# A change to a kernel

A Trainium2 kernel in raw Bass. Each change is traced through the code before it is run; then its result is given, and at the end why.

## The inputs

The reference program's inputs, by name, type and shape:

~~~text
x: float32 [4, 512, 512]
ctx_512: float32 [4, 512, 128]
L0_xattn_W0: float32 [8, 128, 64]
L0_xattn_a_self0: float32 [8, 64]
L0_xattn_a_neigh0: float32 [8, 64]
L0_xattn_b0: float32 [8, 64]
L0_xattn_W1: float32 [8, 512, 64]
L0_xattn_a_self1: float32 [8, 64]
L0_xattn_a_neigh1: float32 [8, 64]
L0_xattn_b1: float32 [8, 64]
L0_ffn_Wr: float32 [512, 1]
L0_ffn_br: float32 [1]
L0_ffn_W1: float32 [512, 2048]
L0_ffn_b1: float32 [2048]
L0_ffn_W2: float32 [2048, 512]
L0_ffn_b2: float32 [512]
L1_xattn_Wq: float32 [2048, 512]
L1_xattn_w_kc_q: float32 [16, 128, 384]
L1_xattn_w_kc_kv: float32 [16, 128, 128]
L1_xattn_W_qr: float32 [16, 384, 64]
L1_xattn_W_kr: float32 [16, 128, 64]
L1_xattn_Wo: float32 [512, 2048]
L1_ffn_SU_ug: float32 [512]
L1_ffn_SU_dp: float32 [2048]
L1_ffn_Wscale_ug: float32 [4096]
L1_ffn_Wscale_dp: float32 [512]
L1_ffn_W_up: float32 [2048, 512]
L1_ffn_W_gate: float32 [2048, 512]
L1_ffn_W_down: float32 [512, 2048]
~~~

## The kernel

This version passes the check below. Parts that the changes do not touch are left out, as marked.

~~~python
from contextlib import ExitStack
import concourse.bass as bass
from concourse import mybir
ALU = mybir.AluOpType
ACT = mybir.ActivationFunctionType
AX = mybir.AxisListType
F32 = mybir.dt.float32
P = 128
B, N, D = 4, 512, 512
NT = N // P
T = B * NT
KD = D // P
F_IN = 128
GH, GO = 8, 64
# ... lines 15 to 18 left out
XH, XR = 16, 64
# ... lines 20 to 24 left out
def layernorm_stats(dve, act, x_res, stats, mean_var, std, rstd, sems):
    stats_done, var_done, std_done, rstd_done = sems
    def on_vector(before=lambda t: None):
        for t in range(T):
            before(t)
            dve.bn_stats(stats[:, t, :], x_res[:, t, :]).then_inc(stats_done, 1)
        dve.wait_ge(stats_done, T)
        for t in range(T):
            dve.bn_aggr(mean_var[:, t, :], stats[:, t, :]).then_inc(stats_done, 1)
        dve.wait_ge(stats_done, 2 * T)
        dve.tensor_scalar(std[:, :], mean_var[:, :, 1], LN_EPS, None, ALU.add).then_inc(var_done, 1)
        dve.wait_ge(std_done, 1)
        dve.reciprocal(rstd[:, :], std[:, :]).then_inc(rstd_done, 1)
        dve.wait_ge(rstd_done, 1)
    def on_scalar():
        act.wait_ge(var_done, 1)
        act.activation(std[:, :], std[:, :], ACT.Sqrt).then_inc(std_done, 1)
    return on_vector, on_scalar
def gat_step(nc, sem, d, x_res, ident, ident_ready, ffn_w1, ffn_w2, ffn_loaded):
    with ExitStack() as ctx:
        sb = lambda name, shape: ctx.enter_context(nc.sbuf_tensor(name, shape, F32))
        ps = lambda name, shape: ctx.enter_context(nc.psum_tensor(name, shape, F32))
        mean_var = sb("g_mean_var", [P, T, 2])
        std, rstd = sb("g_std", [P, T]), sb("g_rstd", [P, T])
# ... lines 49 to 62 left out
        NA, NE = 4, 5
        base = sb("g_base", [P, NA, N])
        expo = sb("g_expo", [P, NE, N])
        neg_max, sums, rsums = sb("g_neg_max", [P, 8]), sb("g_sums", [P, 8]), sb("g_rsums", [P, 8])
        probs_t = sb("g_probs_t", [P, 2, NT, N])
        low, high = sb("g_low", [P, N]), sb("g_high", [P, N])
        product = low
        stats = high[:, 0:T * 6].rearrange("p (t s) -> p t s", t=T)
        neigh_ps = [ps(f"g_neigh_ps{i}", [P, N]) for i in range(2)]
        relu_ps = [ps(f"g_relu_ps{i}", [P, N]) for i in range(2)]
        turn_ps = [ps(f"g_turn_ps{i}", [P, N]) for i in range(2)]
# ... lines 74 to 76 left out
        ln_sems = [sem("g_stats_done"), sem("g_var_done"), sem("g_std_done"), sem("g_rstd_done")]
# ... lines 78 to 80 left out
        relu_ready, expo_ready, exp_done = sem("g_relu_ready"), sem("g_expo_ready"), sem("g_exp_done")
        rsum_ready, probs_ready = sem("g_rsum_ready"), sem("g_probs_ready")
        turned, turn_free = sem("g_turned"), sem("g_turn_free")
# ... lines 84 to 87 left out
        TILES = GH * NT
        L_USES = 1 + NT + TILES
        USES = 2 * L_USES + NT
        assert USES % 2 == 0
        LAG = 4
# ... lines 93 to 123 left out
        def _(pe):
# ... lines 125 to 127 left out
            with pe.Fori(0, B) as b:
# ... lines 129 to 135 left out
                for layer in range(2):
# ... lines 137 to 167 left out
                    def attend(h, ks):
# ... lines 169 to 174 left out
                        half = (h % 2) * GO
# ... lines 176 to 248 left out
        def _(dve):
# ... lines 250 to 269 left out
            with dve.Fori(0, B) as b:
                M_STEPS = 2 * NT + NT + 1 + NT
                for t in range(NT):
                    dve.tensor_scalar(mask[:, t, :], x_res[:, bass.ds(b * NT + t, 1), :].rearrange("p a c -> p (a c)"),
                                      mean_var[:, bass.ds(b * NT + t, 1), 0], rstd[:, bass.ds(b * NT + t, 1)],
                                      ALU.subtract, ALU.mult).then_inc(mask_step, 1)
# ... lines 276 to 283 left out
                dve.tensor_scalar(mask_max[:, :], row_min[:, :], MASK_VAL, None, ALU.mult).then_inc(mask_step, 1)
                dve.wait_ge(mask_step, b * M_STEPS + 3 * NT + 1)
                for t in range(NT):
                    dve.tensor_scalar(mask[:, t, :], mask[:, t, :], MASK_VAL, mask_max[:, t:t + 1],
                                      ALU.mult, ALU.subtract).then_inc(mask_step, 1)
                dve.tensor_copy(ctx_t[:, :, :], ctx_in[:, bass.ds(b, 1), :]).then_inc(ctx_ready, 1)
                for layer in range(2):
                    target = [hidden_t, last_t][layer]
                    u = use_of(layer, 0)
                    dve.wait_ge(turned, b * USES + u + 1)
# ... lines 294 to 296 left out
                    dve.tensor_copy(self_neigh[:, :, :], columns).then_inc(turn_free, 1)
                    def copy(k):
                        u = use_of(layer, 1 + k)
                        dve.wait_ge(turned, b * USES + u + 1)
                        if k < NT:
                            dve.tensor_copy(feat[:, k, :], turn_ps[u % 2][:, :]).then_inc(turn_free, 1)
# ... lines 303 to 307 left out
                        dve.tensor_copy(probs_t[:, g % 2, :, t * P:(t + 1) * P],
                                        turn_ps[u % 2][:, :].rearrange("p (k n) -> p k n", k=NT)
                                        ).then_inc(turn_free, 1)
# ... lines 311 to 323 left out
                    for i in range(TILES + NT + LAG):
# ... lines 325 to 334 left out
                        if 1 <= i <= TILES:
                            j = layer * TILES + i - 1
                            dve.wait_ge(exp_done, b * 2 * TILES + j + 1)
                            dve.reciprocal(rsums[:, j % 8:j % 8 + 1], sums[:, j % 8:j % 8 + 1]).then_inc(rsum_ready, 1)
                            dve.wait_ge(rsum_ready, b * 2 * TILES + j + 1)
                            dve.tensor_scalar(expo[:, j % NE, :], expo[:, j % NE, :], rsums[:, j % 8:j % 8 + 1], None,
                                              ALU.mult).then_inc(probs_ready, 1)
# ... lines 342 to 347 left out
                for t in range(NT):
                    u = use_of(2, t)
                    dve.wait_ge(turned, b * USES + u + 1)
                    x_tile = x_res[:, bass.ds(b * NT + t, 1), :].rearrange("p a c -> p (a c)")
                    dve.tensor_tensor(x_tile, x_tile, turn_ps[u % 2][:, :], ALU.add).then_inc(turn_free, 1)
class DownButterflies:
# ... lines 354 to 369 left out
    def step(self, pool, s, n):
# ... lines 371 to 379 left out
class DownWeights:
# ... lines 381 to 383 left out
        self.turned = sb("d_turned", [P, 2, self.K, D])
# ... lines 385 to 423 left out
    def scale_out(self, pool, g):
# ... lines 425 to 429 left out
        for k in self.group(g):
            pool.wait_ge(self.signed, k + 1)
            pool.tensor_tensor(self.mixed[:, k % self.K, :], self.mixed[:, k % self.K, :], self.scale[:, :],
                               ALU.mult).then_inc(self.scaled, 1)
def routed_ffn_step(nc, sem, d, x_res, ident, ffn_w1, ffn_w2, ffn_loaded, down_mixed):
    with ExitStack() as ctx:
        sb = lambda name, shape: ctx.enter_context(nc.sbuf_tensor(name, shape, F32))
        ps = lambda name, shape: ctx.enter_context(nc.psum_tensor(name, shape, F32))
        PT = 2 * NT
        KH = DFF // P
        stats, mean_var = sb("r_stats", [P, T, 6]), sb("r_mean_var", [P, T, 2])
        std, rstd = sb("r_std", [P, T]), sb("r_rstd", [P, T])
        wr_row, b2_row = sb("r_wr_row", [P, D]), sb("r_b2_row", [P, D])
        br, b1 = sb("r_br", [P, 1]), sb("r_b1", [P, KH])
        before, not_before = sb("r_before", [P, NT, N]), sb("r_not_before", [P, NT, N])
# ... lines 445 to 453 left out
        expo, weight = sb("r_expo", [P, PT]), sb("r_weight", [P, T])
# ... lines 455 to 462 left out
        turn_ps = [ps(f"r_turn_ps{i}", [P, N]) for i in range(2)]
        hidden_ps = [ps(f"r_hidden_ps{i}", [P, N]) for i in range(2)]
        loaded = sem("r_loaded")
        ln_sems = [sem("r_stats_done"), sem("r_var_done"), sem("r_std_done"), sem("r_rstd_done")]
        y_ready, dot_done, logit_ready = sem("r_y_ready"), sem("r_dot_done"), sem("r_logit_ready")
        row_filled, row_copied, max_ready = sem("r_row_filled"), sem("r_row_copied"), sem("r_max_ready")
        exp_done, count_done, rank_ready = sem("r_exp_done"), sem("r_count_done"), sem("r_rank_ready")
        chosen, total_filled, total_step = sem("r_chosen"), sem("r_total_filled"), sem("r_total_step")
        onehot_ready, gathered, fx_copied = sem("r_onehot_ready"), sem("r_gathered"), sem("r_fx_copied")
        turned, turn_copied, y_added = sem("r_turned"), sem("r_turn_copied"), sem("r_y_added")
# ... lines 473 to 488 left out
        def _(pool):
            for pair in range(2):
                for i in range(PT):
                    pool.wait_ge(y_ready, pair * PT + i + 1)
# ... lines 493 to 498 left out
        def _(pe):
            down_weights.matmuls(pe, 0)
            pe.wait_ge(loaded, 16 * LOADS)
            for pair in range(2):
# ... lines 503 to 512 left out
                pe.matmul(total_ps[:, 0:PT], ones[:, :], expo[:, :], start=True, stop=True).then_inc(total_filled, 1)
                pe.wait_ge(onehot_ready, PT * (pair + 1))
# ... lines 515 to 521 left out
                for half in range(2):
                    if pair:
                        pe.wait_ge(turn_copied, 2 * (pair - 1) + half + 1)
# ... lines 525 to 527 left out
                    last.then_inc(turned, 1)
# ... lines 529 to 548 left out
            for tile in range(T):
                pe.wait_ge(out_ready, tile // PT + 1)
# ... lines 551 to 555 left out
        def _(act):
            layernorm_stats(None, act, x_res, stats, mean_var, std, rstd, ln_sems)[1]()
            down_weights.sign(act, 0)
            for pair in range(2):
                act.wait_ge(max_ready, pair + 1)
                act.wait_ge(logit_ready, pair + 1)
                for g in range(2):
                    act.activation(expo[:, g * NT:(g + 1) * NT], logit[:, g * NT:(g + 1) * NT], ACT.Exp,
                                   bias=neg_max[:, g:g + 1]).then_inc(exp_done, 1)
# ... lines 565 to 572 left out
        def _(dve):
            layernorm_stats(dve, None, x_res, stats, mean_var, std, rstd, ln_sems)[0]()
            dve.wait_ge(loaded, 16 * LOADS)
            for pair in range(2):
                if pair:
                    dve.wait_ge(gathered, pair)
                    dve.wait_ge(y_added, pair * PT)
                for i in range(PT):
                    tile = pair * PT + i
                    dve.tensor_scalar(y[:, i, :], x_res[:, tile, :], mean_var[:, tile, 0:1], rstd[:, tile:tile + 1],
                                      ALU.subtract, ALU.mult).then_inc(y_ready, 1)
                for i in range(PT):
                    n = pair * PT + i
                    dve.wait_ge(y_ready, n + 1)
                    if i == 0 and pair:
                        dve.wait_ge(count_done, 2 * PT * pair)
                    if i >= 2:
                        dve.wait_ge(dot_done, n - 1)
                    dve.tensor_tensor_reduce(scratch[:, i % 2, :], y[:, i, :], wr_row[:, :], 1.0, 0.0,
                                             ALU.mult, ALU.add, dots[:, i:i + 1]).then_inc(dot_done, 1)
                dve.wait_ge(dot_done, PT * (pair + 1))
                if pair:
                    dve.wait_ge(exp_done, 2 * pair)
                    dve.wait_ge(row_filled, 2 * pair)
                    dve.wait_ge(onehot_ready, PT * pair)
# ... lines 598 to 613 left out
                dve.wait_ge(count_done, 2 * PT * (pair + 1))
                dve.tensor_tensor(rank[:, :], above[:, 0, :], above[:, 1, :], ALU.add).then_inc(rank_ready, 1)
                dve.wait_ge(rank_ready, pair + 1)
                if pair:
                    dve.wait_ge(turned, 2 * pair)
# ... lines 619 to 623 left out
                dve.wait_ge(exp_done, 2 * pair + 2)
                dve.tensor_tensor(expo[:, :], expo[:, :], picked[:, :], ALU.mult).then_inc(chosen, 1)
# ... lines 626 to 631 left out
                for g in range(2):
                    at = (2 * pair + g) * NT
# ... lines 634 to 639 left out
                for half in range(2):
                    dve.wait_ge(turned, 2 * pair + half + 1)
                    at = pair * PT + half * NT
# ... lines 643 to 649 left out
            for tile in range(T):
                dve.wait_ge(scattered, tile + 1)
                dve.scalar_tensor_tensor(x_res[:, tile, :], turn_ps[tile % 2][:, :], weight[:, tile:tile + 1],
                                         x_res[:, tile, :], ALU.mult, ALU.add).then_inc(x_updated, 1)
def cross_attention_step(nc, sem, d, x_res, ident):
    with ExitStack() as outer:
        keep = lambda name, shape: outer.enter_context(nc.sbuf_tensor(name, shape, F32))
        XP = XH // 2
        q_w = keep("x_q_w", [P, KD, XH * XR])
        o_w = keep("x_o_w", [P, XH, D])
        kr_w = keep("x_kr_w", [P, XH * XR])
        kv = keep("x_kv", [P, T, F_IN])
        kv_t = keep("x_kv_t", [P, B, N])
        with ExitStack() as ctx:
            sb = lambda name, shape: ctx.enter_context(nc.sbuf_tensor(name, shape, F32))
            ps = lambda name, shape: ctx.enter_context(nc.psum_tensor(name, shape, F32))
# ... lines 666 to 669 left out
            swapped, cos, sin = sb("x_swapped", [P, T, F_IN]), sb("x_cos", [P, NT, F_IN]), sb("x_sin", [P, NT, F_IN])
# ... lines 671 to 677 left out
            block = ctx.enter_context(nc.Block())
            AP_, QP, OP = 2, KD * 2, XH
            wo_v = d["wo"]
            @block.sync
            def _(sp):
# ... lines 683 to 685 left out
                for n in range(XH // 2):
                    if n >= 2:
                        sp.wait_ge(filled, AP_ + QP + 2 * n - 2)
                    at = 2 * (n % 2)
                    sp.dma_start(wo_t[:, at:at + 2, :], wo_v[:, 2 * n:2 * n + 2, :]).then_inc(o_loaded[n % 2], 16)
            @block.gpsimd
            def _(pool):
                steps = 0
                def step(ins):
# ... lines 695 to 699 left out
                for b in range(B):
                    at = slice(b * NT, (b + 1) * NT)
                    step(pool.tensor_tensor(kv[:, at, :], kv[:, at, :], cos[:, :, :], ALU.mult))
                    step(pool.tensor_tensor(swapped[:, at, :], swapped[:, at, :], sin[:, :, :], ALU.mult))
                    step(pool.tensor_tensor(kv[:, at, :], kv[:, at, :], swapped[:, at, :], ALU.add))
                pool.wait_ge(ctx_loaded, 16 * 10)
                pool.wait_ge(tables_loaded, 32)
                for b in range(B):
                    step(pool.tensor_tensor(kv_t[:, b, :], kv_t[:, b, :], cos_t[:, :], ALU.mult))
                    step(pool.tensor_tensor(swapped_t[:, b, :], swapped_t[:, b, :], sin_t[:, :], ALU.mult))
                    step(pool.tensor_tensor(kv_t[:, b, :], kv_t[:, b, :], swapped_t[:, b, :], ALU.add))
            @block.tensor
            def _(pe):
# ... lines 713 to 718 left out
                for half in range(AP_):
                    out = begin()
                    for i in range(8):
                        h = half * 8 + i
                        for c in range(KC):
                            last = pe.matmul(out[:, i * XR:(i + 1) * XR], kcq_t[:, c, h, :], wqr[:, c, h, :],
# ... lines 725 to 729 left out
                for c in range(KD):
                    for half in range(2):
                        out = begin()
                        for i in range(8):
                            h = half * 8 + i
                            last = pe.matmul(out[:, i * XR:(i + 1) * XR], wq[:, h, c * P:(c + 1) * P],
# ... lines 736 to 739 left out
                for h in range(XH):
# ... lines 741 to 745 left out
            def _(act):
                ctx_v = d["ctx"].rearrange("b (t p) f -> p (b t) f", p=P)
                H = F_IN // 2
                ctx_t_v = d["ctx_t"].rearrange("b f n -> f b n")
                for dst, src in ((kv[:, :, :], ctx_v), (swapped[:, :, 0:H], ctx_v[:, :, H:F_IN]),
                                 (swapped[:, :, H:F_IN], ctx_v[:, :, 0:H]), (cos[:, :, :], d["cos"]),
                                 (sin[:, :, :], d["sin"]), (kr_w[:, :].rearrange("p (h r) -> p h r", h=XH),
                                                            d["wkr"]),
                                 (kv_t[:, :, :], ctx_t_v),
                                 (kckv[:, :, :], d["kckv"])):
                    act.dma_start(dst, src).then_inc(ctx_loaded, 16)
                act.dma_start(cos_t[:, :], d["cos_t"]).then_inc(tables_loaded, 16)
                act.dma_start(sin_t[:, :], d["sin_t"]).then_inc(tables_loaded, 16)
                act.wait_ge(rope_step, 3 * B)
                act.dma_start(swapped_t[0:H, :, :], ctx_t_v[H:F_IN]).then_inc(ctx_loaded, 16)
                act.dma_start(swapped_t[H:F_IN, :, :], ctx_t_v[0:H]).then_inc(ctx_loaded, 16)
            @block.vector
            def _(dve):
                use = 0
                for half in range(AP_):
                    dve.wait_ge(filled, use + 1)
                    dve.tensor_copy(latent[:, half * 8:(half + 1) * 8, :], mm_ps[use % 4][:, :].rearrange(
                        "p (h r) -> p h r", h=8)).then_inc(copied, 1)
                    use += 1
                for c in range(KD):
                    for half in range(2):
                        dve.wait_ge(filled, use + 1)
                        dve.tensor_copy(q_w[:, c, half * N:(half + 1) * N], mm_ps[use % 4][:, :]).then_inc(copied, 1)
                        use += 1
                for h in range(XH):
                    dve.wait_ge(filled, use + 1)
# ... lines 777 to 783 stand in the diff
            NE = 4
# ... lines 785 to 844 stand in the diff
                            pe.wait_ge(probs_ready, b * TILES + n + 1)
                            for c in range(NT):
# ... lines 847 to 932 stand in the diff
        sb = lambda name, shape, dt=F32: ctx.enter_context(nc.sbuf_tensor(name, shape, dt))
        ps = lambda name, shape: ctx.enter_context(nc.psum_tensor(name, shape, F32))
        stats, mean_var = sb("f_stats", [P, T, 6]), sb("f_mean_var", [P, T, 2])
        std, rstd = sb("f_std", [P, T]), sb("f_rstd", [P, T])
        hadamard, su_up = sb("f_hadamard", [P, P]), sb("f_su_up", [P, KD])
        scales = sb("f_scales", [P, 2, KF])
        scale_now = sb("f_scale_now", [P, 2, 2])
        y, y_t, half_t = sb("f_y", [P, NT, D]), sb("f_y_t", [P, KD, N]), sb("f_half_t", [P, KD, N])
        mixed = [sb("f_mixed_high", [P, B, KD, N], F32R), sb("f_mixed_low", [P, B, KD, N], F32R)]
        WCOLS = 2 * KD * P + D
        raw = sb("f_raw", [P, 2, WCOLS])
        split = [sb("f_w_high", [P, 2, WCOLS], F32R), sb("f_w_low", [P, 2, WCOLS], F32R)]
        silu, z = sb("f_silu", [P, 2, N]), sb("f_z", [P, 2, N])
        z_split = [sb("f_z_high", [P, 2, N], F32R), sb("f_z_low", [P, 2, N], F32R)]
        turn_ps = [ps(f"f_turn_ps{i}", [P, N]) for i in range(2)]
        gate_ps = [ps(f"f_gate_ps{i}", [P, N]) for i in range(2)]
        up_ps = [ps(f"f_up_ps{i}", [P, N]) for i in range(2)]
        down_ps = [ps(f"f_down_ps{i}", [P, N]) for i in range(2)]
        HIGH, LOW = 0, 1
        PRODUCTS = ((HIGH, LOW), (LOW, HIGH), (HIGH, HIGH))
        small_loaded, scales_ready = sem("f_small_loaded"), sem("f_scales_ready")
        raw_loaded = [sem("f_raw_loaded0"), sem("f_raw_loaded1")]
        w_high, w_ready = sem("f_w_high"), sem("f_w_ready")
        ln_sems = [sem("f_stats_done"), sem("f_var_done"), sem("f_std_done"), sem("f_rstd_done")]
        y_ready, turned, y_copied = sem("f_y_ready"), sem("f_turned"), sem("f_y_copied")
        mix_step, mixed_filled = sem("f_mix_step"), sem("f_mixed_filled")
        mixed_high, mixed_ready = sem("f_mixed_high"), sem("f_mixed_ready")
        gate_filled, up_filled, silu_ready = sem("f_gate_filled"), sem("f_up_filled"), sem("f_silu_ready")
        z_ready, z_high, z_low = sem("f_z_ready"), sem("f_z_high"), sem("f_z_low")
        down_filled, down_free, stored = sem("f_down_filled"), sem("f_down_free"), sem("f_stored")
        block = ctx.enter_context(nc.Block())
        LOOPS = (KF - 2) // 2
        @block.sync
        def _(sp):
# ... lines 967 to 969 left out
            def load(g, i):
# ... lines 971 to 973 left out
                ug = d["up_gate"][:, g, :] if static else d["up_gate"][:, bass.ds(g, 1), :].rearrange(
                    "p a n -> p (a n)")
                dn = d["down"][:, g, :] if static else d["down"][:, bass.ds(g, 1), :].rearrange("p a n -> p (a n)")
# ... lines 977 to 980 left out
            with sp.Fori(0, LOOPS) as i:
# ... lines 982 to 984 left out
            for b in range(B):
                sp.wait_ge(down_free, ((KF - 1) * B + b + 1) * NT + 2)
                sp.dma_start(out_v[b], x_res[:, b * NT:(b + 1) * NT, :]).then_inc(stored, 16)
            sp.wait_ge(stored, 16 * B)
        @block.gpsimd
        def _(pool):
            def weights_low(g, i):
                pool.wait_ge(w_high, 3 * g + 3)
                third = WCOLS // 3
                for n in range(3):
                    cols = slice(n * third, (n + 1) * third)
                    last = pool.tensor_tensor(split[LOW][:, i, cols], raw[:, i, cols],
                                              split[HIGH][:, i, cols].bitcast(F32), ALU.subtract)
                last.then_inc(w_ready, 1)
            def chunk(g, i, more=True):
                for b in range(B):
                    s = g * B + b
                    pool.wait_ge(z_high, s + 1)
                    pool.tensor_tensor(z_split[LOW][:, b % 2, :], z[:, b % 2, :],
                                       z_split[HIGH][:, b % 2, :].bitcast(F32), ALU.subtract).then_inc(z_low, 1)
                    if b == 2 and more:
                        weights_low(g + 1, 1 - i)
            pool.sem_inc(z_low, 2)
            weights_low(0, 0)
            chunk(0, 0)
            with pool.Fori(0, LOOPS) as i:
# ... lines 1011 to 1014 left out
        def _(pe):
            def turns(b):
                pe.wait_ge(y_ready, b * NT + NT)
                for c in range(KD):
# ... lines 1019 to 1022 left out
                    for t in range(NT):
                        last = pe.transpose(turn_ps[c % 2][:, t * P:(t + 1) * P], y[:, t, c * P:(c + 1) * P],
                                            ident[:, :])
                    last.then_inc(turned, 1)
            def mix(b):
                pe.wait_ge(mix_step, b * 4 + 4)
                for c in range(KD):
# ... lines 1030 to 1033 left out
                    pe.matmul(turn_ps[c % 2][:, :], hadamard[:, :], y_t[:, c, :], start=True, stop=True
                              ).then_inc(mixed_filled, 1)
            def up_gate(g, i, b, first=False):
# ... lines 1037 to 1041 left out
                for which, (target, filled, free) in enumerate(((gate_ps, gate_filled, silu_ready),
# ... lines 1043 to 1045 left out
                    for c in range(KD):
                        at = (which * KD + c) * P
# ... lines 1048 to 1061 left out
            pe.sem_inc(down_filled, 2 * NT)
# ... lines 1063 to 1086 left out
        def _(act):
            def weights_high(g, i, loads):
# ... lines 1089 to 1092 left out
                for n in range(3):
                    cols = slice(n * third, (n + 1) * third)
                    act.activation(split[HIGH][:, i, cols], raw[:, i, cols], ACT.Copy).then_inc(w_high, 1)
            def turned_copies(b):
                for c in range(KD):
                    act.wait_ge(turned, b * KD + c + 1)
                    act.activation(y_t[:, c, :], turn_ps[c % 2][:, :], ACT.Copy, scale=su_up[:, c:c + 1]
                                   ).then_inc(y_copied, 1)
            def mixed_highs(b):
                for c in range(KD):
                    act.wait_ge(mixed_filled, b * KD + c + 1)
                    act.activation(mixed[HIGH][:, b, c, :], turn_ps[c % 2][:, :], ACT.Copy).then_inc(mixed_high, 1)
            def hidden(g, i, b):
# ... lines 1106 to 1114 left out
                act.activation(z_split[HIGH][:, b % 2, :], z[:, b % 2, :], ACT.Copy).then_inc(z_high, 1)
            act.sem_inc(silu_ready, 2)
            weights_high(0, 0, 1)
            layernorm_stats(None, act, x_res, stats, mean_var, std, rstd, ln_sems)[1]()
# ... lines 1119 to 1140 left out
        def _(dve):
            dve.sem_inc(z_ready, 2)
            dve.sem_inc(down_free, 2)
            layernorm_stats(dve, None, x_res, stats, mean_var, std, rstd, ln_sems)[0]()
# ... lines 1145 to 1147 left out
            def normed(b):
                if b:
                    dve.wait_ge(turned, b * KD)
                for t in range(NT):
                    tile = b * NT + t
                    dve.tensor_scalar(y[:, t, :], x_res[:, tile, :], mean_var[:, tile, 0:1], rstd[:, tile:tile + 1],
                                      ALU.subtract, ALU.mult).then_inc(y_ready, 1)
            def butterflies(b):
                dve.wait_ge(y_copied, b * KD + KD)
                done = b * 4
                for step, source, target in ((1, y_t, half_t), (2, half_t, y_t)):
# ... lines 1159 to 1161 left out
                    dve.tensor_tensor(t[:, :, 1], s[:, :, 0], s[:, :, 1], ALU.subtract).then_inc(mix_step, 1)
                    done += 2
                    dve.wait_ge(mix_step, done)
            def mixed_lows(b):
                for c in range(KD):
                    dve.wait_ge(mixed_high, b * KD + c + 1)
                    dve.tensor_tensor(mixed[LOW][:, b, c, :], turn_ps[c % 2][:, :],
                                      mixed[HIGH][:, b, c, :].bitcast(F32), ALU.subtract).then_inc(mixed_ready, 1)
            def hidden(g, i, b):
# ... lines 1171 to 1179 left out
                dve.scalar_tensor_tensor(z[:, b % 2, :], up_ps[b % 2][:, :], scale_now[:, i, 1:2], silu[:, b % 2, :],
                                         ALU.mult, ALU.mult).then_inc(z_ready, 1)
# ... lines 1182 to 1213 left out
def build(nc, a, out):
    with ExitStack() as ctx:
        sem = lambda name: ctx.enter_context(nc.semaphore(name))
        x_res = ctx.enter_context(nc.sbuf_tensor("x_res", [P, T, D], F32))
        ident = ctx.enter_context(nc.sbuf_tensor("ident", [P, P], F32))
# ... lines 1219 to 1221 left out
        with ExitStack() as ffn:
# ... lines 1223 to 1225 left out
            with nc.Block() as block:
                @block.sync
                def _(sp):
                    sp.dma_start(ident[:, :], a["ident"]).then_inc(ident_ready, 16)
# ... lines 1230 to 1240 left out
        cross_attention_step(nc, sem, dict(wq=a["wq"], kcq=a["kcq"], wqr=a["wqr"],
                                           wo=a["wo"], kckv=a["kckv"], wkr=a["wkr"],
                                           ctx=a["ctx_512"], ctx_t=a["ctx_t"], cos=a["cos"], sin=a["sin"],
                                           cos_t=a["cos_t"], sin_t=a["sin_t"]), x_res, ident)
        gated_ffn_step(nc, sem, dict(up_gate=a["up_gate"], down=down_mixed, hadamard=a["hadamard"],
                                     su_up=a["su_up"], up_scale=a["up_scale"], gate_scale=a["gate_scale"]),
                       x_res, ident, out)
# ... lines 1248 to 1305 left out
~~~

## The check

Each version is built for the chip and then run in the instruction-level simulator with its race detector on. The run must end, and the outputs must be finite and agree with the reference within bounds. A version can fail by a data race, a semaphore race, a deadlock, NaN or inf, wrong values, a read of memory that it has not written, or a refusal by the build. The simulator fills memory that was never written with NaN and refuses most reads of bytes that still belong to an earlier tile. The race detector takes semaphore waits and drains, with what follows from them, as order. Queue order serves between TensorE's matmuls and transposes, except in the row-tile case below; on another engine it does not order a compute instruction's write after an earlier compute instruction's read, whatever the distance. It also counts as data races, when nothing orders them, two engines on one PSUM bank and 32-partition quadrant, reads included; two matmuls from different row tiles of one tiling mode into one bank and quadrant; and two Pool instructions in which different Q7 cores both read or both write the same 16 partitions, the cores being counted from each operand's start partition. A wait on an engine's compute instruction covers its earlier compute instructions. Most reads of SBUF or PSUM bytes last written under another tensor's name are refused, padding included.

## Change 1, to the kernel above

~~~diff
--- before.py
+++ after.py
@@ -777,7 +777,8 @@
                     dve.tensor_copy(o_w[:, h, :], mm_ps[use % 4][:, :]).then_inc(copied, 1)
                     use += 1
         with ExitStack() as ctx:
-            sb = lambda name, shape: ctx.enter_context(nc.sbuf_tensor(name, shape, F32))
+            F32R = mybir.dt.float32r
+            sb = lambda name, shape, dt=F32: ctx.enter_context(nc.sbuf_tensor(name, shape, dt))
             ps = lambda name, shape: ctx.enter_context(nc.psum_tensor(name, shape, F32))
             stats, mean_var = sb("x_stats", [P, T, 6]), sb("x_mean_var", [P, T, 2])
             std, rstd = sb("x_std", [P, T]), sb("x_rstd", [P, T])
@@ -785,60 +786,77 @@
             expo = sb("x_expo", [P, NE, N])
             y_t = sb("x_y_t", [P, KD, N])
             kv_now = sb("x_kv_now", [P, NT, F_IN])
-            k_t, q_t = sb("x_k_t", [P, XP, N]), sb("x_q_t", [P, XP, N])
+            kv_split = [sb("x_kv_high", [P, NT, F_IN], F32R), sb("x_kv_low", [P, NT, F_IN], F32R)]
+            kq_split = [sb("x_kq_high", [P, 2, 2, N], F32R), sb("x_kq_low", [P, 2, 2, N], F32R)]
             neg_max, sums, rsums = sb("x_neg_max", [P, 8]), sb("x_sums", [P, 8]), sb("x_rsums", [P, 8])
-            probs_t = sb("x_probs_t", [P, 2, NT, N])
+            probs_split = [sb("x_probs_high", [P, 2, NT, N], F32R), sb("x_probs_low", [P, 2, NT, N], F32R)]
             latent_t = sb("x_latent_t", [P, XH, N])
             score_ps = [ps(f"x_score_ps{i}", [P, N]) for i in range(2)]
             turn_ps = [ps(f"x_turn_ps{i}", [P, N]) for i in range(2)]
             latent_ps = [ps(f"x_latent_ps{i}", [P, N]) for i in range(2)]
             project_ps = [ps(f"x_project_ps{i}", [P, N]) for i in range(2)]
+            HIGH, LOW = 0, 1
+            PRODUCTS = ((HIGH, LOW), (LOW, HIGH), (HIGH, HIGH))
             ln_sems = [sem("x_stats_done"), sem("x_var_done"), sem("x_std_done"), sem("x_rstd_done")]
-            y_ready, kv_ready = sem("x_y_ready"), sem("x_kv_ready")
-            turned, turn_free = sem("x_turned"), sem("x_turn_free")
+            y_ready, kv_ready, kv_high, kv_low = sem("x_y_ready"), sem("x_kv_ready"), sem("x_kv_high"), sem("x_kv_low")
+            turned, turn_high, turn_free = sem("x_turned"), sem("x_turn_high"), sem("x_turn_free")
             projected, project_free = sem("x_projected"), sem("x_project_free")
+            kq_high = sem("x_kq_high")
             scored, max_ready, exp_done = sem("x_scored"), sem("x_max_ready"), sem("x_exp_done")
             rsum_ready, probs_ready = sem("x_rsum_ready"), sem("x_probs_ready")
             latent_filled, latent_free = sem("x_latent_filled"), sem("x_latent_free")
             TILES = XH * NT
+            PT = 2 * NT
             USES = NT + TILES
             PUSES = 2 * XP + NT
             LAG = 3
+            OUT_AT = TILES + 2 * NT
             block = ctx.enter_context(nc.Block())
             @block.tensor
             def _(pe):
-                pe.sem_inc(latent_filled, 2)
-                with pe.Fori(0, B) as b:
-                    for t in range(NT):
-                        pe.wait_ge(turn_free, b * USES + t + 1)
-                        pe.wait_ge(y_ready, b * NT + t + 1)
-                        for c in range(KD):
-                            last = pe.transpose(turn_ps[t % 2][:, c * P:(c + 1) * P], expo[:, t, c * P:(c + 1) * P],
-                                                ident[:, :])
-                        last.then_inc(turned, 1)
-                    for n in range(2 * XP):
-                        pair = n % XP
-                        cols = slice(pair * 2 * XR, (pair + 1) * 2 * XR)
-                        pe.wait_ge(project_free, b * PUSES + n + 1)
-                        if n < XP:
-                            last = pe.matmul(project_ps[n % 2][:, :], kr_w[:, cols],
-                                             kv_t[:, bass.ds(b, 1), :].rearrange("p a n -> p (a n)"),
-                                             start=True, stop=True)
-                        else:
-                            if n == XP:
-                                pe.wait_ge(turn_free, b * USES + NT + 2)
-                            for c in range(KD):
-                                last = pe.matmul(project_ps[n % 2][:, :], q_w[:, c, cols], y_t[:, c, :],
-                                                 start=(c == 0), stop=(c == KD - 1))
-                        last.then_inc(projected, 1)
-                    pe.wait_ge(project_free, b * PUSES + 2 * XP + 2)
-                    for i in range(TILES + 2 * NT + 1):
+                def turn_y(b, t):
+                    pe.wait_ge(turn_free, b * USES + t + 1)
+                    pe.wait_ge(y_ready, b * NT + t + 1)
+                    for c in range(KD):
+                        last = pe.transpose(turn_ps[t % 2][:, c * P:(c + 1) * P], expo[:, t, c * P:(c + 1) * P],
+                                            ident[:, :])
+                    last.then_inc(turned, 1)
+                def keys(b, pair, count):
+                    pe.wait_ge(project_free, count + 1)
+                    pe.matmul(project_ps[0][:, :], kr_w[:, pair * P:(pair + 1) * P],
+                              kv_t[:, bass.ds(b, 1), :].rearrange("p a n -> p (a n)"), start=True, stop=True
+                              ).then_inc(projected, 1)
+                def queries(pair, c, count):
+                    if c == 0:
+                        pe.wait_ge(project_free, count + 1)
+                    q = pe.matmul(project_ps[1][:, :], q_w[:, c, pair * P:(pair + 1) * P], y_t[:, c, :],
+                                  start=(c == 0), stop=(c == KD - 1))
+                    if c == KD - 1:
+                        q.then_inc(projected, 1)
+                def first_pair(b, count):
+                    keys(b, 0, count)
+                    pe.wait_ge(turn_free, b * USES + NT + 2)
+                    for c in range(KD):
+                        queries(0, c, count + 1)
+                def graph(b, final):
+                    for i in range(OUT_AT):
                         if i < TILES:
                             h, t = i // NT, i % NT
                             half = slice((h % 2) * XR, (h % 2 + 1) * XR)
+                            if i % PT == 0 and i:
+                                pe.wait_ge(project_free, b * PUSES + 2 * (i // PT) + 2 + 2)
                             pe.wait_ge(exp_done, b * TILES + i + 1)
-                            pe.matmul(score_ps[i % 2][:, :], q_t[half, h // 2, t * P:(t + 1) * P],
-                                      k_t[half, h // 2, :], start=True, stop=True).then_inc(scored, 1)
+                            for n, (q, k) in enumerate(PRODUCTS):
+                                last = pe.matmul(score_ps[i % 2][:, :],
+                                                 kq_split[q][half, h // 2 % 2, 1, t * P:(t + 1) * P],
+                                                 kq_split[k][half, h // 2 % 2, 0, :], start=(n == 0), stop=(n == 2))
+                            last.then_inc(scored, 1)
+                            pair, step = i // PT + 1, i % PT
+                            if pair < XP:
+                                if step == 1:
+                                    keys(b, pair, b * PUSES + 2 * pair)
+                                if 2 <= step < 2 + KD:
+                                    queries(pair, step - 2, b * PUSES + 2 * pair + 1)
                         if 0 <= i - LAG < TILES:
                             n = i - LAG
                             pe.wait_ge(turn_free, b * USES + NT + n + 1)
@@ -847,86 +865,156 @@
                                 last = pe.transpose(turn_ps[n % 2][:, c * P:(c + 1) * P],
                                                     expo[:, n % NE, c * P:(c + 1) * P], ident[:, :])
                             last.then_inc(turned, 1)
-                        if i - 2 * NT >= 0 and i - 2 * NT < TILES:
+                        if i >= 2 * NT:
                             h, k = (i - 2 * NT) // NT, i % NT
                             if k == 0:
                                 pe.wait_ge(turn_free, b * USES + NT + h * NT + NT + 2)
                                 pe.wait_ge(latent_free, b * XH + h + 1)
-                                pe.wait_ge(kv_ready, b + 1)
-                            last = pe.matmul(latent_ps[h % 2][:, :], kv_now[:, k, :], probs_t[:, h % 2, k, :],
-                                             start=(k == 0), stop=(k == NT - 1))
+                                pe.wait_ge(kv_low, b + 1)
+                            for n, (w, p) in enumerate(PRODUCTS):
+                                last = pe.matmul(latent_ps[h % 2][:, :], kv_split[w][:, k, :],
+                                                 probs_split[p][:, h % 2, k, :], start=(k == 0 and n == 0),
+                                                 stop=(k == NT - 1 and n == 2))
                             if k == NT - 1:
                                 last.then_inc(latent_filled, 1)
+                        if not final and 0 <= i - TILES - LAG < NT:
+                            turn_y(b + 1, i - TILES - LAG)
+                    count = b * PUSES + 2 * XP
+                    if not final:
+                        first_pair(b + 1, count)
+                        count = count + 2
                     pe.wait_ge(latent_free, b * XH + XH + 2)
                     for t in range(NT):
-                        pe.wait_ge(project_free, b * PUSES + 2 * XP + t + 1)
+                        pe.wait_ge(project_free, count + t + 1)
                         for h in range(XH):
                             last = pe.matmul(project_ps[t % 2][:, :], latent_t[:, h, t * P:(t + 1) * P], o_w[:, h, :],
                                              start=(h == 0), stop=(h == XH - 1))
                         last.then_inc(projected, 1)
+                pe.sem_inc(latent_filled, 2)
+                for t in range(NT):
+                    turn_y(0, t)
+                first_pair(0, 0)
+                pe.wait_ge(project_free, 2 + 2)
+                with pe.Fori(0, B - 1) as b:
+                    graph(b, final=False)
+                graph(B - 1, final=True)
             @block.scalar
             def _(act):
-                act.sem_inc(exp_done, 2)
-                act.sem_inc(turn_free, 2)
-                act.sem_inc(latent_free, 2)
-                layernorm_stats(None, act, x_res, stats, mean_var, std, rstd, ln_sems)[1]()
-                with act.Fori(0, B) as b:
-                    for t in range(NT):
-                        act.wait_ge(turned, b * USES + t + 1)
-                        act.activation(y_t[:, :, t * P:(t + 1) * P], turn_ps[t % 2][:, :].rearrange(
-                            "p (c n) -> p c n", c=KD), ACT.Copy).then_inc(turn_free, 1)
-                    for i in range(TILES + LAG + 2):
+                def kq_highs(count, parity, which):
+                    act.wait_ge(projected, count + 1)
+                    act.activation(kq_split[HIGH][:, parity, which, :], project_ps[which][:, :], ACT.Copy
+                                   ).then_inc(kq_high, 1)
+                def graph(b, final):
+                    act.wait_ge(turned, b * USES + NT)
+                    act.wait_ge(kv_ready, b + 1)
+                    act.wait_ge(latent_filled, b * XH + 2)
+                    act.activation(kv_split[HIGH][:, :, :], kv_now[:, :, :], ACT.Copy).then_inc(kv_high, 1)
+                    for i in range(OUT_AT + 1):
                         if i < TILES:
                             act.wait_ge(max_ready, b * TILES + i + 1)
                             act.activation(expo[:, i % NE, :], score_ps[i % 2][:, :], ACT.Exp,
                                            bias=neg_max[:, i % 8:i % 8 + 1], accum_out=sums[:, i % 8:i % 8 + 1]
                                            ).then_inc(exp_done, 1)
+                        pair, step = i // PT + 1, i % PT
+                        if pair < XP and step in (2, 6):
+                            kq_highs(b * PUSES + 2 * pair + (step == 6), pair % 2, int(step == 6))
                         n = i - LAG
                         if 0 <= n < TILES:
                             h, t = n // NT, n % NT
                             act.wait_ge(turned, b * USES + NT + n + 1)
                             if t == 0:
                                 act.wait_ge(latent_filled, b * XH + h + 1)
-                            act.activation(probs_t[:, h % 2, :, t * P:(t + 1) * P],
+                            act.activation(probs_split[HIGH][:, h % 2, :, t * P:(t + 1) * P],
                                            turn_ps[n % 2][:, :].rearrange("p (k n) -> p k n", k=NT), ACT.Copy
-                                           ).then_inc(turn_free, 1)
-                        if n >= 2 * NT and n % NT == 1 and n // NT - 2 < XH:
-                            h = n // NT - 2
+                                           ).then_inc(turn_high, 1)
+                        if i >= 3 * NT and i % NT == 0:
+                            h = i // NT - 3
                             act.wait_ge(latent_filled, b * XH + h + 1 + 2)
                             act.activation(latent_t[:, h, :], latent_ps[h % 2][:, :], ACT.Copy).then_inc(latent_free, 1)
-                    act.wait_ge(latent_filled, b * XH + XH + 2)
-                    act.activation(latent_t[:, XH - 1, :], latent_ps[(XH - 1) % 2][:, :], ACT.Copy
-                                   ).then_inc(latent_free, 1)
+                    if not final:
+                        for which in range(2):
+                            kq_highs(b * PUSES + 2 * XP + which, 0, which)
+                act.sem_inc(exp_done, 2)
+                act.sem_inc(latent_free, 2)
+                layernorm_stats(None, act, x_res, stats, mean_var, std, rstd, ln_sems)[1]()
+                for which in range(2):
+                    kq_highs(which, 0, which)
+                with act.Fori(0, B - 1) as b:
+                    graph(b, final=False)
+                graph(B - 1, final=True)
             @block.vector
             def _(dve):
-                dve.sem_inc(project_free, 2)
-                layernorm_stats(dve, None, x_res, stats, mean_var, std, rstd, ln_sems)[0]()
-                with dve.Fori(0, B) as b:
-                    for t in range(NT):
-                        dve.tensor_scalar(expo[:, t, :], x_res[:, bass.ds(b * NT + t, 1), :].rearrange("p a c -> p (a c)"),
-                                          mean_var[:, bass.ds(b * NT + t, 1), 0], rstd[:, bass.ds(b * NT + t, 1)],
-                                          ALU.subtract, ALU.mult).then_inc(y_ready, 1)
+                def normed(b, t):
+                    dve.tensor_scalar(expo[:, t, :], x_res[:, bass.ds(b * NT + t, 1), :].rearrange("p a c -> p (a c)"),
+                                      mean_var[:, bass.ds(b * NT + t, 1), 0], rstd[:, bass.ds(b * NT + t, 1)],
+                                      ALU.subtract, ALU.mult).then_inc(y_ready, 1)
+                def y_copy(b, t):
+                    dve.wait_ge(turned, b * USES + t + 1)
+                    dve.tensor_copy(y_t[:, :, t * P:(t + 1) * P], turn_ps[t % 2][:, :].rearrange(
+                        "p (c n) -> p c n", c=KD)).then_inc(turn_free, 1)
+                def kq_lows(count, parity, which):
+                    dve.wait_ge(kq_high, count + 1)
+                    dve.tensor_tensor(kq_split[LOW][:, parity, which, :], project_ps[which][:, :],
+                                      kq_split[HIGH][:, parity, which, :].bitcast(F32), ALU.subtract
+                                      ).then_inc(project_free, 1)
+                def graph(b, final):
                     dve.tensor_copy(kv_now[:, :, :], kv[:, bass.ds(b * NT, NT), :]).then_inc(kv_ready, 1)
-                    for n in range(2 * XP):
-                        dve.wait_ge(projected, b * PUSES + n + 1)
-                        dve.tensor_copy([k_t, q_t][n // XP][:, n % XP, :], project_ps[n % 2][:, :]
-                                        ).then_inc(project_free, 1)
-                    for i in range(TILES + 1):
+                    for i in range(OUT_AT + 1):
                         if i < TILES:
                             dve.wait_ge(scored, b * TILES + i + 1)
                             dve.tensor_reduce(neg_max[:, i % 8:i % 8 + 1], score_ps[i % 2][:, :], AX.X, ALU.max,
                                               negate=True).then_inc(max_ready, 1)
-                        if i:
+                        if 1 <= i <= TILES:
                             n = i - 1
                             dve.wait_ge(exp_done, b * TILES + n + 1 + 2)
                             dve.reciprocal(rsums[:, n % 8:n % 8 + 1], sums[:, n % 8:n % 8 + 1]).then_inc(rsum_ready, 1)
                             dve.wait_ge(rsum_ready, b * TILES + n + 1)
                             dve.tensor_scalar(expo[:, n % NE, :], expo[:, n % NE, :], rsums[:, n % 8:n % 8 + 1], None,
                                               ALU.mult).then_inc(probs_ready, 1)
+                        if i == 1:
+                            dve.wait_ge(kv_high, b + 1)
+                            dve.tensor_tensor(kv_split[LOW][:, :, :], kv_now[:, :, :],
+                                              kv_split[HIGH][:, :, :].bitcast(F32), ALU.subtract).then_inc(kv_low, 1)
+                        pair, step = i // PT + 1, i % PT
+                        if pair < XP and step in (3, 6):
+                            which = int(step == 6)
+                            kq_lows(b * 2 * XP + 2 * pair + which, pair % 2, which)
+                        n = i - LAG - 1
+                        if 0 <= n < TILES:
+                            h, t = n // NT, n % NT
+                            at = slice(t * P, (t + 1) * P)
+                            dve.wait_ge(turn_high, b * TILES + n + 1)
+                            dve.tensor_tensor(probs_split[LOW][:, h % 2, :, at],
+                                              turn_ps[n % 2][:, :].rearrange("p (k n) -> p k n", k=NT),
+                                              probs_split[HIGH][:, h % 2, :, at].bitcast(F32), ALU.subtract
+                                              ).then_inc(turn_free, 1)
+                        if not final and 0 <= i - TILES < NT:
+                            t = i - TILES
+                            dve.wait_ge(turned, b * USES + USES - NT + t + 1)
+                            normed(b + 1, t)
+                        if not final and 0 <= i - TILES - LAG - 1 < NT:
+                            y_copy(b + 1, i - TILES - LAG - 1)
+                    count = b * PUSES + 2 * XP
+                    if not final:
+                        for which in range(2):
+                            kq_lows(b * 2 * XP + 2 * XP + which, 0, which)
+                        count = count + 2
                     for t in range(NT):
-                        dve.wait_ge(projected, b * PUSES + 2 * XP + t + 1)
+                        dve.wait_ge(projected, count + t + 1)
                         x_tile = x_res[:, bass.ds(b * NT + t, 1), :].rearrange("p a c -> p (a c)")
                         dve.tensor_tensor(x_tile, x_tile, project_ps[t % 2][:, :], ALU.add).then_inc(project_free, 1)
+                dve.sem_inc(turn_free, 2)
+                dve.sem_inc(project_free, 2)
+                layernorm_stats(dve, None, x_res, stats, mean_var, std, rstd, ln_sems)[0]()
+                for t in range(NT):
+                    normed(0, t)
+                for t in range(NT):
+                    y_copy(0, t)
+                for which in range(2):
+                    kq_lows(which, 0, which)
+                with dve.Fori(0, B - 1) as b:
+                    graph(b, final=False)
+                graph(B - 1, final=True)
 def gated_ffn_step(nc, sem, d, x_res, ident, out):
     F32R = mybir.dt.float32r
     with ExitStack() as ctx:
~~~

### Trace

1. The hunks in order.
   - Hunk 1: `sb` gains a dtype argument, and `F32R` is bound.
   - Hunk 2, buffers: `k_t`, `q_t` and `probs_t` go. `kv_split`, `kq_split` and `probs_split` come as F32R high/low pairs. The eight PSUM tensors stay.
   - Hunk 2, semaphores: `kv_high`, `kv_low`, `turn_high` and `kq_high` are new.
   - Hunk 2, PE: `turn_y`, `keys`, `queries`, `first_pair` and `graph`. Projections are spread through the score loop, and batch b+1 starts inside batch b.
   - Hunk 3: three products per latent matmul. ACT takes the high copies and DVE the low ones. The `turn_free` seed moves to DVE. `Fori` covers B-1 batches and the last is static.

   Constants: NT=4, TILES=64, PT=8, USES=68, PUSES=20, OUT_AT=72, XP=8.

2. Space in bytes per partition.
   - x_res 32768, ident 512, q_w 16384, o_w 32768, kr_w 4096, kv 8192, kv_t 8192.
   - expo 8192, y_t 8192, kv_now 2048, kv_split 4096, kq_split 16384, probs_split 32768, latent_t 32768.
   - Statistics and small rows: 384+128+128+96 = 736.

   The sum is 208096. The Trainium skill's SBUF page gives about 208 KiB usable, which leaves about 4,700. Lines 1219 to 1221 are left out, so a small outer tensor there cannot be excluded. The printed tensors fit. PSUM holds eight tensors of one bank each, as before.

3. Operand legality. Both operands of each new product are F32R. Their bytes are written through F32R outputs by ACT Copy or DVE subtract, the form `mixed` and `z_split` already have. DVE's low instruction has one PSUM input and one SBUF input, within the PSUM page's limit of one PSUM tensor input. Both views in the `probs_split` subtraction are [128,4,128]. Stationary operands are 128 columns and outputs are one bank.

4. `project_free`: does each count match its bank's last use? DVE seeds 2.
   - First pair: uses 0 and 1 wait for 1 and 2, then PE waits for `2 + 2`, so both lows are done.
   - b=0, i=1: `keys(b, 1, 2)` waits for 3, use 0 freed. Queries at i=2..5 wait for 4.
   - i=8 waits for 0+2+2+2=6: uses 2 and 3 freed, so pair 1 is split. i=56 waits for 18: uses through 15.
   - After the loop, count=16. The next pair takes 16 and 17, and out takes 18..21. Out t=0 waits for 19 (use 16 freed) and t=1 for 20 (use 17), so the next graph's i=0 finds pair 0 ready without a wait of its own.
   - b=1, pair 1 is use 22, equal to 20+2. The final batch has count 76 and outs 76..79.

   Key parity is always bank 0 and query parity bank 1. This closes.

5. `kq_high`: initial counts are 0 and 1. Pair p of batch b uses 16b+2p+which, and the next batch's pair uses 16b+16+which. ACT emits 14+2 per non-final batch in that order. ACT takes keys at step 2 and queries at step 6. DVE subtracts at steps 3 and 6, after `dve.wait_ge(kq_high, count + 1)`. ACT and DVE therefore never read one project bank together.

6. Could `kq_split` be overwritten while PE reads it? Pair 2 writes parity 0 at i=10, after ACT's `max_ready` wait for tile 10. That follows `scored` for tile 10, hence all matmuls of pair 0 (tiles 0..7). DVE's low follows the same ACT instruction. The next batch's pair 0 overwrites parity 0 long after tile 55. This closes.

7. Row tiles. Tile 2 uses partitions 0..63 and tile 4 uses 64..127, both in `score_ps[0]`. Tile 4 waits for exp_done 5, meaning tile 2's exponential has finished after its matmuls. The three products of one tile share a row tile. No overlap.

8. `turned` and `turn_free`: use number 68b+t for y, 68b+4+n for probabilities.
   - Probability transposes run at i=3..66 and `turn_y(b+1, t)` at i=67..70.
   - `turn_y(b+1,0)` waits for 68(b+1)+1: use 66 of batch b, which is n=62, freed by DVE at i=66.
   - `normed(b+1, t)` at i=64+t waits for turned 68b+65+t, which is n=60+t, the last reader of expo slot t.
   - `y_copy` runs at i=68..71. The last low (n=63) runs at i=67, so the increments stay in use order.
   - First pair of b+1 waits for 68(b+1)+6, all four copies.

   All `turn_free` increments are now DVE's, seed included. ACT's high read precedes DVE's low read through `turn_high`.

9. Does ACT overwrite expo before y is transposed? `act.wait_ge(turned, b * USES + NT)` precedes the exponentials. Later, exp i follows the wait for transpose i-4 made at i-1. This closes. `y_t` is rewritten after a `turned` wait that PE signals behind its last query at i=53.

10. Latents.
   - Head h is filled at PE i=8+4h..11+4h. Its wait 68b+4+4h+4+2 means lows through n=4h+3, which DVE gives at i=4h+7.
   - ACT's high write for head h at t=0 waits for head h-2 (seed 2), complete at PE i=4h+3. PE needs only n=4h-2's low to get there, so no cycle forms.
   - ACT copies head h at i=12+4h. Head 15 falls at i=72, inside `range(OUT_AT + 1)`. The removed tail copy is thus covered.
   - `start=(k == 0 and n == 0)` opens one group per bank.

11. `kv_now` and `kv_split`: DVE rewrites `kv_now` while its own low subtraction of the previous batch was its last reader. Queue order alone would not do. PE waited on `kv_low` before the latents, and DVE later waited on `projected` from PE, so the order follows. ACT's rewrite of the high part waits for latent_filled 16b+2, all earlier heads. Low rewrites follow `kv_high`.

12. Smaller reuse. Exp i writes `sums` slot i%8 after `max_ready`, which DVE signals behind reciprocal i-2. `neg_max` slot i is rewritten after `exp_done` waits. `rsums` slot n is rewritten after `scored`, which PE gives behind a `probs_ready` wait for n-8. `latent_t` is rewritten after ACT waits on DVE that waited on later PE scores, behind the out matmuls.

13. Batch end: PE's first pair needs `y_copy` at DVE i≤71. ACT's highs follow i=72, DVE's lows follow, and then out. PE's out waits for latent_free 16b+18, already given at ACT i=72. No engine waits on a later step of another. At start, DVE norms and copies before PE's queries. `kv_ready` comes after the initial lows, which need only ACT's highs placed before `graph`.

14. Values: high×low, low×high and high×high are summed, and only low×low is dropped, as in the gated FFN. Query index 1 and key index 0 match the writers' `which`.

15. No fault was found. The riskiest access is the next batch's y written into `expo` during the current batch, closed by `dve.wait_ge(turned, b * USES + USES - NT + t + 1)`. The remaining risk is the close space total and a 64-row F32R matmul, on which the Trainium skill does not say. The forecast is a pass.

Verdict before the run: it passes the check (chance of passing: 86 in 100).

### Result

The version passed the check.

## Why change 1 passed

A near version failed with a data race:

~~~text
PsumBankConflict: PSUM bank conflict (core 0): PE WRITE(x_project_ps0) and the earlier DVE READ(x_project_ps0) both use PSUM bank 6, partitions 0-31, and nothing orders them: the earlier instruction is DVE instruction #2093 and engine PE is only synchronized with DVE instructions through #2092.
Prior Instruction I-8796 : DVE TensorTensor wait:S[x_kq_high]>=R[DVE_tmp_8793] out=[dt.float32r@x_kq_low_set:[[2048, 128], [1, 512]]] in=[dt.float32@x_project_ps0_set:[[512, 128], [1, 512]], dt.float32@x_kq_high_set:[[2048, 128], [1, 512]]] op=AluOpType.subtract  update:S[x_kq_low]++1
[cut]
~~~

From that version to this one:

~~~diff
--- before.py
+++ after.py
@@ -802,5 +802,5 @@
             turned, turn_high, turn_free = sem("x_turned"), sem("x_turn_high"), sem("x_turn_free")
             projected, project_free = sem("x_projected"), sem("x_project_free")
-            kq_high, kq_low = sem("x_kq_high"), sem("x_kq_low")
+            kq_high = sem("x_kq_high")
             scored, max_ready, exp_done = sem("x_scored"), sem("x_max_ready"), sem("x_exp_done")
             rsum_ready, probs_ready = sem("x_rsum_ready"), sem("x_probs_ready")
@@ -844,6 +844,6 @@
                             h, t = i // NT, i % NT
                             half = slice((h % 2) * XR, (h % 2 + 1) * XR)
-                            if i % PT == 0:
-                                pe.wait_ge(kq_low, b * 2 * XP + 2 * (i // PT) + 2)
+                            if i % PT == 0 and i:
+                                pe.wait_ge(project_free, b * PUSES + 2 * (i // PT) + 2 + 2)
                             pe.wait_ge(exp_done, b * TILES + i + 1)
                             for n, (q, k) in enumerate(PRODUCTS):
@@ -895,4 +895,5 @@
                     turn_y(0, t)
                 first_pair(0, 0)
+                pe.wait_ge(project_free, 2 + 2)
                 with pe.Fori(0, B - 1) as b:
                     graph(b, final=False)
@@ -956,6 +957,5 @@
                     dve.tensor_tensor(kq_split[LOW][:, parity, which, :], project_ps[which][:, :],
                                       kq_split[HIGH][:, parity, which, :].bitcast(F32), ALU.subtract
-                                      ).then_inc(kq_low, 1)
-                    dve.sem_inc(project_free, 1)
+                                      ).then_inc(project_free, 1)
                 def graph(b, final):
                     dve.tensor_copy(kv_now[:, :, :], kv[:, bass.ds(b * NT, NT), :]).then_inc(kv_ready, 1)
~~~

The weakest spot is the handover of `project_ps` from DVE's low subtraction back to PE. In this version `kq_lows` ends in `).then_inc(project_free, 1)`, on the subtraction that reads the bank. PE's next write there waits on `project_free`, so it waits for that read to finish.

The near version put `kq_low` on the subtraction and followed it with a bare `dve.sem_inc(project_free, 1)`. The message says PE was synchronized "only" through #2092, while the subtraction reading `x_project_ps0` is #2093. So the bare increment did not carry its completion. The PSUM page gives the same rule: an increment on a trailing nop is no completion signal, and it belongs on the engine instruction or on a drain. The message gives the verdict on the pair.

The PE write is not named. Within the score loop the old `kq_low` wait covered each pair before the next `keys`. Likely it is the output projection at t=0, which follows the next batch's pair 0 and whose only wait for that pair's subtraction is on `project_free`. Now its wait in batch 0 is 16+2+0+1=19: seed 2 plus 17 subtractions, so use 16 is covered. The waits moved to `project_free` also count right: 4 before the loop, 6 at i=8, 18 at i=56.

On a chip. No chip run of this version is shown, and a pass in the simulator leaves that open.

The trace in hindsight. The forecast was right. Step 4 decided it: its `project_free` counts (3, 4, 6, 18, 19, 20) all recount. It never said that the `project_free` increment sits on the subtraction, which is what the near version lacked, and step 15 ranked the `expo` reuse as riskiest.

Step 3 is false in "by ACT Copy or DVE subtract, the form `mixed` and `z_split` already have": the low half of `z_split` is written by `pool.tensor_tensor`; only `mixed` has that form. The same step's "DVE's low instruction has one PSUM input and one SBUF input" does not hold for `kv_split`, whose low subtraction reads two SBUF tensors, `kv_now` and `kv_split[HIGH]`.

The space sum of 208096 recounts. Step 2 rested on left-out lines for the outer tensors; the pass settles, for the build and simulator, that it fits and that the 64-row F32R matmul is accepted.

To carry over. When a change lets one semaphore both free a PSUM bank and announce a result, check that its increment is on the instruction that last reads the bank or on a later compute instruction of that engine, not on a separate increment after it with no wait for that read or drain between, and recount the waits moved to it.
